# A change to a kernel

A Trainium2 kernel in raw Bass. Each change is traced through the code before it is run; then its result is given, and at the end why.

## The inputs

From the reference program:

~~~python
kernel_name = 'mk_adaln_ffn_d2_seqx_r4_fc2c5a'
~~~

The reference program's inputs, by name, type and shape:

~~~text
x: float32 [128, 64, 256]
cond_1024: float32 [128, 256]
L0_cond_W: float32 [256, 512]
L0_cond_b: float32 [256]
L0_cond_alpha: float32 [256]
L0_ffn_clip_x: float32 [1]
L0_ffn_clip_down: float32 [1]
L0_ffn_w_gate: float32 [704, 256]
L0_ffn_w_up: float32 [704, 256]
L0_ffn_w_down: float32 [256, 704]
L1_cond_w_q: float32 [256, 256]
L1_cond_b_q: float32 [256]
L1_cond_w_k: float32 [256, 256]
L1_cond_b_k: float32 [256]
L1_cond_w_v: float32 [256, 256]
L1_cond_b_v: float32 [256]
L1_cond_w_o: float32 [256, 256]
L1_cond_b_o: float32 [256]
L1_cond_w_f1: float32 [256, 1024]
L1_cond_b_f1: float32 [1024]
L1_cond_w_f2: float32 [1024, 256]
L1_cond_b_f2: float32 [256]
L1_cond_w_ada: float32 [256, 1536]
L1_cond_b_ada: float32 [1536]
L1_ffn_weight: float32 [256, 256]
L1_ffn_bias: float32 [256]
~~~

## The kernel

This version passes the check below. Parts that the changes do not touch are left out, as marked.

~~~python
import math
from contextlib import ExitStack
import numpy as np
import concourse.bass as bass
from concourse import mybir
F32 = mybir.dt.float32
BF16 = mybir.dt.bfloat16
I32 = mybir.dt.int32
ALU = mybir.AluOpType
ACT = mybir.ActivationFunctionType
AX = mybir.AxisListType
P = 128
B, T, D = 128, 64, 256
C = D // P
ROWS = B * T
# ... lines 16 to 19 left out
HEADS, HD = 16, 16
PAIRS = HEADS // 2
NG = 16
GR = ROWS // NG
GT = GR // P
GB = GR // T
# ... lines 26 to 32 left out
CLIP = math.atanh(MAX_TANH)
LN_EPS = 1e-6
FP6_MAX = 7.5
def _beta(a, b):
    return math.exp(math.lgamma(a) + math.lgamma(b) - math.lgamma(a + b))
TO_HEADS = _beta(HD / 2, 0.5) / _beta(D / 2, 0.5)
# ... lines 39 to 49 left out
    def wait(self, back=0):
# ... lines 51 to 58 left out
    def sb(self, name, shape, dt=F32):
        return self.ctx.enter_context(self.nc.sbuf_tensor(self.prefix + name, shape, dt))
    def ps(self, name, shape, dt=F32):
        return self.ctx.enter_context(self.nc.psum_tensor(self.prefix + name, shape, dt))
# ... lines 63 to 69 left out
def prepare(nc, dr, k):
    ctx = ExitStack()
    with ctx:
# ... lines 73 to 99 left out
        loaded = {n: m.sem("ld_" + n) for n in
                  ("w0", "cond", "small", "rows", "gate", "down", "mx", "f1", "f2", "ada", "keep")}
# ... lines 102 to 115 left out
        def _(sp):
            sp.dma_start(w0[:, :, :], dr["L0_cond_W"].rearrange("(c p) n -> p c n", p=P)).then_inc(loaded["w0"], 16)
            sp.dma_start(cond[:, :], dr["cond_1024"]).then_inc(loaded["cond"], 16)
            sp.dma_start(f1[:, :, :], dr["L1_cond_w_f1"].rearrange("(c p) n -> p c n", p=P)).then_inc(loaded["f1"], 16)
            sp.dma_start(ff[:, :, 0:D], dr["L1_cond_w_f2"].rearrange("(c p) n -> p c n", p=P)).then_inc(loaded["f2"], 16)
            for v, w in enumerate(("L0_ffn_w_gate", "L0_ffn_w_up")):
                sp.dma_start(wg[:, v, 0:IC - 1, :], dr[w][0:(IC - 1) * P, :].rearrange("(c p) n -> p c n", p=P)).then_inc(loaded["gate"], 16)
                sp.dma_start(wg[0:INNER - (IC - 1) * P, v, IC - 1, :], dr[w][(IC - 1) * P:INNER, :]).then_inc(loaded["gate"], 16)
            sp.dma_start(wd[:, :, :], dr["L0_ffn_w_down"].rearrange("(c p) n -> p c n", p=P)).then_inc(loaded["down"], 16)
            sp.dma_start(wmx[:, :, :], dr["L1_ffn_weight"].rearrange("(c p) n -> p c n", p=P)).then_inc(loaded["mx"], 16)
# ... lines 126 to 132 stand in the diff
            with nc.allow_non_contiguous_dma(reason="256 values, once"):
                sp.dma_start(k["d_dram"].rearrange("(c p) -> p c", p=P), dcol[:, :]).then_inc(stored, 16)
            sp.wait_ge(stored, 16)
# ... lines 136 to 142 stand in the diff
                return dr[name].rearrange("(a n) -> a n", a=1).broadcast_to([P, n])
            with nc.allow_non_contiguous_dma(reason="vectors of a few hundred values, once"):
                act.dma_start(k["b0"][:, :], dr["L0_cond_b"].rearrange("(c p) -> p c", p=P)).then_inc(loaded["small"], 16)
                act.dma_start(k["leak"][:, :], dr["L0_cond_alpha"].rearrange("(c p) -> p c", p=P)).then_inc(loaded["small"], 16)
                act.dma_start(b1c[:, :], dr["L1_cond_b_f1"].rearrange("(c p) -> p c", p=P)).then_inc(loaded["small"], 16)
                act.dma_start(badat[:, :], dr["L1_cond_b_ada"].rearrange("(c p) -> p c", p=P)).then_inc(loaded["small"], 16)
            for v, at in enumerate((2, 5)):
                act.dma_start(badag[:, v, :], row("L1_cond_b_ada", 6 * D)[:, at * D:(at + 1) * D]).then_inc(loaded["rows"], 16)
            for i, b in enumerate(("L1_cond_b_q", "L1_cond_b_k", "L1_cond_b_v")):
                act.dma_start(k["bqkv"][:, i * D:(i + 1) * D], row(b, D)).then_inc(loaded["rows"], 16)
            for name, b in (("bo", "L1_cond_b_o"), ("b2", "L1_cond_b_f2"), ("bmx", "L1_ffn_bias")):
                act.dma_start(k[name][:, :], row(b, D)).then_inc(loaded["rows"], 16)
            for i, b in enumerate(("L0_ffn_clip_x", "L0_ffn_clip_down")):
                act.dma_start(k["clips"][:, i:i + 1], row(b, 1)).then_inc(loaded["rows"], 16)
            act.wait_ge(loaded["rows"], 10 * 16)
# ... lines 158 to 168 left out
        def _(dve):
# ... lines 170 to 172 left out
            for a in range(2):
                c.do(nc.vector.tensor_reduce(out=k["mask"][:, a:a + 1],
                                             in_=k["ident"][:, :].rearrange("p (g a d) -> p g a d", a=2, d=HD)[:, :, a, :],
                                             axis=AX.XY, op=ALU.add))
            dve.wait_ge(loaded["small"], 4 * 16)
# ... lines 178 to 190 left out
            dve.wait_ge(loaded["gate"], 4 * 16)
# ... lines 192 to 201 left out
            dve.wait_ge(loaded["down"], 16)
# ... lines 203 to 210 left out
            dve.wait_ge(loaded["mx"], 16)
# ... lines 212 to 223 left out
            for v in range(2):
                for cc in range(C):
                    evac(11 + 2 * v + cc, k["wgt"][:, v, cc, :], pH[2 * v + cc][:, 0:IC * P])
# ... lines 227 to 231 left out
            for j in range(8):
                v, cc = (0, 1, 3, 4)[j // 2], j % 2
                dve.wait_ge(tr_done, 18 + j // 4)
                nc.vector.tensor_scalar(k["adat"][:, j // 2, cc, :], pA[2 + j // 4][:, (j % 4) * P:(j % 4 + 1) * P],
                                        badat[:, C * v + cc:C * v + cc + 1], 1.0 if v in (1, 4) else 0.0,
                                        ALU.add, ALU.add).then_inc(evac_done, 1)
            dve.wait_ge(tr_done, 20)
            dve.wait_ge(loaded["rows"], 10 * 16)
            nc.vector.tensor_tensor(gout[:, :, :], pA[0][:, :].rearrange("p (v n) -> p v n", v=2), badag[:, :, :], ALU.add).then_inc(g_ready, 1)
        @block.tensor
        def _(pe):
            pe.wait_ge(ident_ready, 2)
            pe.wait_ge(loaded["w0"], 16)
            for half in range(2):
                for ic in range(2 * half, 2 * half + 2):
                    for oc in range(C):
                        at = (ic - 2 * half) * D + oc * P
                        last = nc.tensor.transpose(pA[half][:, at:at + P], w0[:, oc, ic * P:(ic + 1) * P], k["ident"][:, :])
                last.then_inc(tr_done, 1)
            pe.wait_ge(loaded["cond"], 16)
            for cc in range(C):
                last = nc.tensor.transpose(pA[2][:, cc * P:(cc + 1) * P], cond[:, cc * P:(cc + 1) * P], k["ident"][:, :])
            last.then_inc(tr_done, 1)
            pe.wait_ge(loaded["f1"], 16)
            pe.wait_ge(evac_done, 3)
            for j in range(4):
                if j >= 2:
                    pe.wait_ge(f1t_ready, j - 1)
                for f in range(2):
                    for rc in range(C):
                        at = f * D + rc * P
                        last = nc.tensor.transpose(pA[j % 2][:, at:at + P], f1[:, rc, (2 * j + f) * P:(2 * j + f + 1) * P], k["ident"][:, :])
                last.then_inc(tr_done, 1)
            pe.wait_ge(loaded["f2"], 16)
# ... lines 266 to 279 left out
            for v in range(2):
                for cc in range(C):
                    for j in range(IC):
                        last = nc.tensor.transpose(pH[2 * v + cc][:, j * P:(j + 1) * P], wgq[:, v, j, cc * P:(cc + 1) * P], k["identb"][:, :])
# ... lines 284 to 286 left out
            for j in range(IC):
                n = min(P, INNER - j * P)
                for rc in range(C):
                    at = (j % 3) * D + rc * P
                    last = nc.tensor.transpose(pH[j // 3][0:n, at:at + P], wdq[:, rc, j * P:j * P + n], k["identb"][:, :])
            last.then_inc(tr_done, 1)
            pe.wait_ge(q_ready, 3)
            for cc in range(C):
                for rc in range(C):
                    last = nc.tensor.transpose(pA[3][:, cc * D + rc * P:cc * D + (rc + 1) * P], wmq[:, rc, cc * P:(cc + 1) * P], k["ident"][:, :])
            last.then_inc(tr_done, 1)
            pe.wait_ge(loaded["ada"], 16)
            pe.wait_ge(evac_done, 15)
            for j in range(8):
                v, cc = (0, 1, 3, 4)[j // 2], j % 2
                for kc in range(C):
                    last = nc.tensor.matmul(pA[2 + j // 4][:, (j % 4) * P:(j % 4 + 1) * P],
                                            wada[:, kc, v * D + cc * P:v * D + (cc + 1) * P], k["condt"][:, kc, :],
# ... lines 305 to 307 left out
            for v, at in enumerate((2, 5)):
                for kc in range(C):
                    last = nc.tensor.matmul(pA[0][:, v * D:(v + 1) * D], k["condt"][:, kc, :],
                                            wada[:, kc, at * D:(at + 1) * D], start=(kc == 0), stop=(kc == C - 1))
# ... lines 312 to 324 left out
def recurrence(nc, dr, k):
    U = 8
    NI = T // U
    H = U // 2
    ctx = ExitStack()
    with ctx:
# ... lines 331 to 355 left out
        def _(sp):
            def load(half, at):
                sp.dma_start(xrow[:, half * H:(half + 1) * H, :], dr["x"][:, bass.ds(at, H), :]).then_inc(x_loaded[half], 16)
            def turn(i, last):
                for half in range(2):
                    if not last:
                        sp.wait_ge(x_turned, i * U + (half + 1) * H)
                        load(half, (i + 1) * U + half * H)
                    for c in range(C):
                        sp.wait_ge(h_ready[c], i * U + (half + 1) * H + 1)
                    sp.dma_start(k["hs"][:, bass.ds(i * 2 + half, 1), :, :].rearrange("p g c r -> p (g c) r"),
                                 hring[:, :, half * H:(half + 1) * H, :].rearrange("p c t b -> p c (t b)")).then_inc(h_stored[half], 16)
            for half in range(2):
                load(half, half * H)
# ... lines 370 to 372 left out
            for half in range(2):
                sp.wait_ge(h_stored[half], 16 * NI)
# ... lines 375 to 410 left out
        def _(act):
# ... lines 412 to 421 left out
            for c in range(C):
                nc.scalar.activation(hring[:, c, U - 1, :], k["condt"][:, c, :], ACT.Copy).then_inc(h_ready[c], 1)
# ... lines 424 to 439 left out
        def _(dve):
# ... lines 441 to 471 left out
            for c in range(C):
                dve.wait_ge(h_ready[c], T + 1)
            nc.vector.tensor_reduce(out=hmax[:, 0:1], in_=hring[:, :, U - 1, :], axis=AX.XY, op=ALU.max,
                                    apply_absolute_value=True).then_inc(max_step, 1)
            dve.wait_ge(max_step, T)
# ... lines 477 to 480 left out
def hidden_slots(k):
    own, hs = k["own"], k["hs"]
    turned = hs[:, :, :, :].rearrange("p g c r -> p (g c r)")
    size = IC * GR
# ... lines 485 to 492 left out
def hidden(nc, dr, k):
    ctx = ExitStack()
    with ctx:
        m = Mem(nc, ctx, "a_")
        rounded = m.sb("rounded", [P, 2, C, GR])
        xq = m.sb("xq", [P, 3, C, GR], BF16)
        silu = m.sb("silu", [P, 4, GR])
# ... lines 500 to 502 left out
        pg = [m.ps(f"pg{i}", [P, GR]) for i in range(4)]
        pu = [m.ps(f"pu{i}", [P, GR]) for i in range(4)]
# ... lines 505 to 539 left out
        def _(pe):
# ... lines 541 to 543 left out
            for g in range(NG):
                pe.wait_ge(xq_ready, g + 1)
                for j in range(IC):
# ... lines 547 to 549 left out
                    for v, ps in enumerate((pg, pu)):
                        for cc in range(C):
                            last = nc.tensor.matmul(ps[n % NB][:, :], k["wgt"][:, v, cc, j * P:(j + 1) * P],
                                                    xq[:, g % 3, cc, :], start=(cc == 0), stop=(cc == C - 1))
# ... lines 554 to 557 left out
        def _(act):
            nc.scalar.activation(k["csig"][:, :], k["clips"][:, :], ACT.Sigmoid).then_inc(sig, 1)
            nc.scalar.preload_act_table(ACT.Silu)
            def round_to(g):
                if g >= 2:
                    act.wait_ge(xq_ready, g - 1)
                nc.scalar.activation(rounded[:, g % 2, :, :], k["hs"][:, g, :, :], ACT.Copy,
                                     bias=ROUND, scale=k["xinv"][:, 0:1]).then_inc(rounded_ready, 1)
            def whole(g):
# ... lines 567 to 572 left out
                nc.scalar.activation(xq[:, g % 3, :, :], rounded[:, g % 2, :, :], ACT.Copy, bias=-ROUND).then_inc(xq_ready, 1)
# ... lines 574 to 578 left out
            for g in range(NG):
                for j in range(IC):
# ... lines 581 to 584 left out
                    nc.scalar.activation(silu[:, n % 4, :], pg[n % NB][:, :], ACT.Silu, scale=k["wxscale"][:, j:j + 1]).then_inc(silu_ready, 1)
# ... lines 586 to 590 left out
        def _(dve):
# ... lines 592 to 611 left out
            def half_max(g, half):
                dve.wait_ge(hid_ready, g * IC + (half + 1) * HC)
                nc.vector.tensor_reduce(out=part[:, 2 * g + half:2 * g + half + 1], in_=place[g][:, half * HC:(half + 1) * HC, :],
# ... lines 615 to 637 left out
def ffn(nc, dr, k):
    ctx = ExitStack()
    with ctx:
        m = Mem(nc, ctx, "b_")
        hq = m.sb("hq", [P, 2, IC, GR], BF16)
# ... lines 643 to 646 left out
        mvt = m.sb("mvt", [P, T, 2])
        pd = [m.ps(f"pd{i}", [P, GR]) for i in range(4)]
        pm = m.ps("pm", [P, 2, T])
# ... lines 650 to 672 left out
        def _(sp):
            def load(n):
                if n >= 2:
                    sp.wait_ge(xout_ready, 2 * (n - 1))
                sp.dma_start(xin[:, n % 2, :, :], steps(dr["x"], order[n])).then_inc(x_loaded[n % 2], 16)
# ... lines 678 to 693 left out
        def _(pe):
            for n in range(NG):
                pe.wait_ge(hq_ready, NQ * (n + 1))
                for half in range(2):
                    at = 2 * n + half
                    if at >= 4:
                        pe.wait_ge(down_read, at - 3)
                    for r in range(2):
                        rows = slice((2 * half + r) * P, (2 * half + r + 1) * P)
                        for j in range(IC):
                            w = min(P, INNER - j * P)
                            last = nc.tensor.matmul(pd[at % 4][:, r * D:(r + 1) * D], hq[0:w, n % 2, j, rows], k["wdt"][0:w, j, :],
                                                    start=(j == 0), stop=(j == IC - 1))
                    last.then_inc(down_ready, 1)
            pe.wait_ge(aggr, T)
            for v in range(2):
                for h in range(2):
                    last = nc.tensor.matmul(pm[h * T:(h + 1) * T, v, :], mvt[:, :, v], k["ident"][:, :].rearrange("p (m h) -> p h m", h=2)[:, h, :],
# ... lines 712 to 714 left out
        def _(act):
            for n, g in enumerate(order):
                if g in SPILLED:
                    act.wait_ge(hid_loaded[SPILLED.index(g)], 16)
                for q in range(NQ):
                    pair = place[g][:, 2 * q:2 * q + 2, :]
                    nc.scalar.activation(pair, pair, ACT.Copy, bias=ROUND, scale=k["hinv"][:, 0:1]).then_inc(level_ready, 1)
        @block.gpsimd
        def _(pool):
            for n in range(NG):
                for half in range(2):
                    pool.wait_ge(down_read, 2 * n + half + 1)
                    if half == 0:
# ... lines 728 to 730 left out
                    pool.tensor_tensor(xout[:, n % 2, 2 * half:2 * half + 2, :], scaled[:, half, :, :],
                                       xin[:, n % 2, 2 * half:2 * half + 2, :], ALU.add).then_inc(xout_ready, 1)
        @block.vector
        def _(dve):
# ... lines 735 to 744 left out
            def scale_rows(n, half):
                dve.wait_ge(down_ready, 2 * n + half + 1)
                if n >= 1:
                    dve.wait_ge(xout_ready, 2 * (n - 1) + half + 1)
                nc.vector.tensor_tensor(scaled[:, half, :, :], pd[(2 * n + half) % 4][:, :].rearrange("p (r d) -> p r d", r=2),
# ... lines 750 to 785 left out
def norm_scales(nc, k, prefix):
    N = ROWS // P
    ctx = ExitStack()
    with ctx:
        m = Mem(nc, ctx, prefix)
        v = {n: m.sb(n, [P, N]) for n in ("m2", "n2", "lg", "n", "rn", "th", "om", "d", "w", "lw", "wm", "at", "s", "vs", "lv", "r")}
# ... lines 792 to 796 left out
        def _(act):
# ... lines 798 to 801 left out
            c.add(nc.scalar.activation(v["n"][:, :], v["lg"][:, :], ACT.Exp, scale=0.5))
            c.add(nc.scalar.activation(v["rn"][:, :], v["lg"][:, :], ACT.Exp, scale=-0.5))
# ... lines 804 to 807 left out
            c.add(nc.scalar.activation(v["r"][:, :], v["lv"][:, :], ACT.Exp, scale=-0.5))
        @block.vector
        def _(dve):
# ... lines 811 to 814 left out
            c.do(nc.vector.tensor_scalar(k["sq"][:, :, 0], t["m2"], float(D), None, ALU.mult))
            c.add(nc.vector.tensor_scalar(k["sq"][:, :, 1], k["sq"][:, :, 0], -1.0, 1.0, ALU.mult, ALU.add))
            nc.vector.tensor_scalar(t["n2"], k["sq"][:, :, 0], EPS * EPS, None, ALU.max).then_inc(norm_sq_ready, 1)
# ... lines 818 to 828 left out
            c.do(nc.vector.scalar_tensor_tensor(t["at"], t["lw"], 0.5, t["d"], ALU.mult, ALU.mult))
            c.do(nc.vector.tensor_tensor(t["s"], t["at"], t["rn"], ALU.mult))
# ... lines 831 to 836 left out
class PoolScalars:
# ... lines 838 to 858 left out
    def clip_scale(self, out, sq, tmp, done):
        self.ts(tmp, sq, EPS * EPS, 0.0, ALU.max, ALU.add)
# ... lines 861 to 883 left out
def row_group(ap, g):
    return ap.rearrange("b t d -> (b t) d")[bass.ds(g * GR, GR), :].rearrange("(j p) d -> p j d", p=P)
def gate_rows(ap, g, half):
    return ap[bass.ds(g * GB, GB), :].rearrange("(j h) d -> h j d", h=2)[half:half + 1, :, :].broadcast_to([T, GT, D])
# ... lines 888 to 903 left out
def attention(nc, dr, k):
    ctx = ExitStack()
    with ctx:
        m = Mem(nc, ctx, "t_")
        QKV = 3 * D
        VW = 2 * HD + 2
        xf = m.sb("xf", [P, GT, D])
        xhat = m.sb("xhat", [P, GT, D])
        utm = m.sb("utm", [P, C, GR])
        ut = m.sb("ut", [P, C, GR])
        usq = utm
        ones = m.sb("ones", [P, 1])
        y = m.sb("y", [P, GT, QKV])
# ... lines 917 to 926 stand in the diff
        yo = m.sb("yo", [P, GT, D])
        a = m.sb("a", [P, GT, D])
        gb = m.sb("gb", [P, GT, D])
        xb = m.sb("xb", [P, GT, D])
        x1 = m.sb("x1", [P, GT, D])
        junk2 = m.sb("junk2", [P, D], BF16)
        junk3 = m.sb("junk3", [P, D], BF16)
        junk4 = m.sb("junk4", [P, D], BF16)
        stats = m.sb("stats", [P, GT, 6])
        NH = GT * 3 * HEADS
        hsum = m.sb("hsum", [P, NH + 3 * GT])
        rnh = m.sb("rnh", [P, NH + 3 * GT])
        sb = m.sb("sb", [P, 3 * GT])
        fac = m.sb("fac", [P, 3 * GT, HEADS])
        eps2 = m.sb("eps2", [P, 1])
        sc = {n: m.sb("s_" + n, [P, GT]) for n in ("lu", "ru", "su", "yn2", "ly", "ry", "sy", "an2", "xa", "la", "rn", "n", "e", "l1", "inv", "ld", "iden",
                                                    "num", "den", "th", "k", "A", "B")}
        S = {n: t[:, :] for n, t in sc.items()}
        fA = m.ps("fA", [P, 1024])
        fB = m.ps("fB", [P, 1024])
        bk = [m.ps(f"bk{i}", [P, 512]) for i in range(4)]
        un2 = bk[3][:, 508:512]
        names = ("xf_loaded", "xb_loaded", "gb_loaded", "qbd_loaded", "x1_stored", "pool_start", "const_ready", "pool_tail", "act_tail", "act_u", "act_y",
                 "xhat_ready", "xt_ready", "utm_ready", "ut_ready", "usq_ready", "un_ready", "su_ready", "qkv_ready",
                 "y_ready", "ysq_ready", "hs_ready", "tot_ready", "lnh_ready", "rn_ready", "sb_ready", "fac_ready", "qk_ready",
                 "vbd_ready", "qkt_ready", "qts_ready", "kpar_ready", "score_ready", "exp_ready", "pv_ready", "rden_ready",
                 "o_ready", "otp_ready", "ot_ready", "yop_ready", "yo_ready", "yn_ready", "sy_ready", "a_ready", "an_ready",
                 "xa_ready", "den_ready", "mob_ready", "ab_ready", "x1_ready", "bst_ready", "mv_ready")
        s = {n: m.sem(n) for n in names}
        block = ctx.enter_context(nc.Block())
        NT = NG + 2
        def stages(i):
# ... lines 959 to 961 left out
        def ada(v, c, g):
            return k["adat"][:, v, c, g * GB:(g + 1) * GB].unsqueeze(2).broadcast_to([P, GB, T])
        def by_batch(x):
            return x.rearrange("p (b t) -> p b t", t=T)
        @block.sync
        def _(sp):
# ... lines 968 to 972 left out
            for i in range(NT):
                head, front, mid, tail = stages(i)
# ... lines 975 to 979 left out
                    sp.dma_start(k["x1"][:, (i - 2) * GT:(i - 1) * GT, :], x1[:, :, :]).then_inc(s["x1_stored"], 16)
                if mid:
                    if i >= 2:
                        sp.wait_ge(s["a_ready"], (i - 1) * GT)
                    sp.dma_start(xb[:, :, :], row_group(k["x_dram"], i - 1)).then_inc(s["xb_loaded"], 16)
                    for h in range(2):
                        sp.dma_start(gb[h * T:(h + 1) * T, :, :], gate_rows(k["g_dram"][0], i - 1, h)).then_inc(s["gb_loaded"], 16)
                if front:
# ... lines 988 to 994 stand in the diff
            start = Chain(pool, s["pool_start"])
            for t, v in ((eps2[:, :], EPS * EPS), (ones[:, :], 1.0), (vbd[:, :, :, :, :], 0.0), (qbd[:, :, :, :], 0.0)):
                start.add(pool.memset(t, v))
            start.wait()
            for h in range(2):
                start.add(pool.memset(vbd[h * T:(h + 1) * T, :, :, :, 2 * HD + h], 1.0))
            start.wait()
            pool.memset(sc["e"][:, 0:1], 0.0).then_inc(s["const_ready"], 1)
# ... lines 1003 to 1021 left out
            def gate_step(i):
# ... lines 1023 to 1032 left out
                ps.tt(S["den"], k["sq"][:, g * GT:(g + 1) * GT, 0], S["th"], ALU.mult)
# ... lines 1034 to 1037 left out
                ps.tt(S["k"], S["k"], k["sq"][:, g * GT:(g + 1) * GT, 1], ALU.mult)
# ... lines 1039 to 1046 left out
            for i in range(NT):
                head, front, mid, tail = stages(i)
                if head:
# ... lines 1050 to 1052 left out
                if front:
# ... lines 1054 to 1056 left out
                    for j in range(GT):
                        pool.tensor_tensor(qk[:, j, :].rearrange("p (h d) -> p h d", d=HD), y[:, j, 0:2 * D].rearrange("p (h d) -> p h d", d=HD),
                                           fac[:, 3 * j:3 * j + 2, :].rearrange("p q h -> p (q h)").unsqueeze(2).broadcast_to([P, 2 * HEADS, HD]),
                                           ALU.mult).then_inc(s["qk_ready"], 1)
                if head:
                    modulate(i + 1)
                    clip_u(i + 1)
                if mid:
# ... lines 1065 to 1067 left out
        def _(pe):
            def turn_x(g):
# ... lines 1070 to 1072 left out
                for c in range(C):
                    for j in range(GT):
                        last = nc.tensor.transpose(fA[:, c * GR + j * P:c * GR + (j + 1) * P], xhat[:, j, c * P:(c + 1) * P], k["ident"][:, :])
                last.then_inc(s["xt_ready"], 1)
            def sum_u(g):
                if g >= 1:
                    pe.wait_ge(s["act_u"], 2 * g - 1)
                    pe.wait_ge(s["kpar_ready"], g * 2 * C)
                pe.wait_ge(s["usq_ready"], (g + 1) * C)
                for j in range(GT):
                    for c in range(C):
                        last = nc.tensor.matmul(un2[:, j:j + 1], usq[:, c, j * P:(j + 1) * P], ones[:, :], start=(c == 0), stop=(c == C - 1))
# ... lines 1085 to 1099 stand in the diff
                    if e == 0:
# ... lines 1101 to 1109 stand in the diff
                    if j == 0:
                        pe.wait_ge(s["ut_ready"], (i + 1) * C)
                    if j == 1 and i >= 2:
                        pe.wait_ge(s["yo_ready"], (i - 1) * C)
                    if j >= 2:
                        pe.wait_ge(s["y_ready"], i * GT + (j - 1))
                    dst = (fA, fB)[j % 2]
                    for w0, w1 in ((0, 512), (512, QKV)):
                        for c in range(C):
                            last = nc.tensor.matmul(dst[:, w0:w1], ut[:, c, j * P:(j + 1) * P], k["wqkv"][:, c, w0:w1],
                                                    start=(c == 0), stop=(c == C - 1))
                    last.then_inc(s["qkv_ready"], 1)
                def turn_qk(b):
                    if b == 2 * C - 1:
                        pe.wait_ge(s["act_u"], 2 * i + 1)
                    for j in range(GT):
                        last = nc.tensor.transpose(bk[b][:, j * P:(j + 1) * P], qk[:, j, b * P:(b + 1) * P], k["ident"][:, :])
# ... lines 1127 to 1140 stand in the diff
                    if mid:
                        pe.wait_ge(s["exp_ready"], i * GB)
                    for b in range(C):
                        turn_qk(b)
                if mid:
                    pe.wait_ge(s["o_ready"], i * GT)
                    if front:
                        pe.wait_ge(s["y_ready"], (i + 1) * GT)
                    for c in range(C):
                        for j in range(GT):
                            last = nc.tensor.transpose(fB[:, c * GR + j * P:c * GR + (j + 1) * P], o[:, j, c * P:(c + 1) * P], k["ident"][:, :])
                        last.then_inc(s["otp_ready"], 1)
                if front:
                    for b in range(C, 2 * C):
                        turn_qk(b)
                if mid:
                    pe.wait_ge(s["ot_ready"], i * C)
                    for j in range(GT):
                        for c in range(C):
                            last = nc.tensor.matmul(fB[:, j * D:(j + 1) * D], ot[:, c, j * P:(j + 1) * P], k["wo"][:, c, :],
# ... lines 1161 to 1163 left out
                if head:
# ... lines 1165 to 1171 left out
        def _(act):
# ... lines 1173 to 1180 left out
            def norms_u(g):
# ... lines 1182 to 1184 left out
                c = Chain(act, s["act_u"], 2 * g)
                c.do(nc.scalar.activation(S["lu"], un2, ACT.Ln, bias=eps2[:, 0:1]))
                c.add(nc.scalar.activation(S["ru"], S["lu"], ACT.Exp, scale=-0.5))
            def turn(i):
                head, front, mid, tail = stages(i)
                def square_y(j):
                    act.wait_ge(s["y_ready"], i * GT + (j + 1))
                    if i >= 1 or j >= 2:
# ... lines 1193 to 1202 stand in the diff
                    for j in range(GT):
                        act.wait_ge(s["a_ready"], g * GT + (j + 1))
                        if i >= 3 or j:
                            act.wait_ge(s["an_ready"], g * GT + j)
                        nc.scalar.activation(junk3[:, :], a[:, j, :], ACT.Square, accum_out=sc["an2"][:, j:j + 1]).then_inc(s["an_ready"], 1)
                def tanh_parts():
                    act.wait_ge(s["an_ready"], (g + 1) * GT)
                    if g >= 1:
                        act.wait_ge(s["mob_ready"], g)
                    c.do(nc.scalar.activation(S["la"], S["an2"], ACT.Ln, bias=eps2[:, 0:1]))
                    c.add(nc.scalar.activation(S["rn"], S["la"], ACT.Exp, scale=-0.5))
                    c.do(nc.scalar.activation(S["n"], S["la"], ACT.Exp, scale=0.5))
                    c.do(nc.scalar.activation(S["e"], S["n"], ACT.Exp, scale=-2.0))
                    c.do(nc.scalar.activation(S["l1"], S["e"], ACT.Ln, bias=ones[:, 0:1]))
                    c.add(nc.scalar.activation(S["inv"], S["l1"], ACT.Exp, scale=-1.0))
                def inverse():
                    act.wait_ge(s["den_ready"], g + 1)
                    c.do(nc.scalar.activation(S["ld"], S["den"], ACT.Ln))
                    c.add(nc.scalar.activation(S["iden"], S["ld"], ACT.Exp, scale=-1.0))
                def scaled_a():
# ... lines 1223 to 1226 left out
                    for j in range(GT):
                        nc.scalar.activation(x1[:, j, :], a[:, j, :], ACT.Copy, scale=sc["B"][:, j:j + 1]).then_inc(s["ab_ready"], 1)
                for e in range(GB):
                    if mid:
                        exponentials(e)
                    if front and e < GT:
# ... lines 1233 to 1238 left out
                        inverse()
                    if front and e == 5:
                        act.wait_ge(s["tot_ready"], i + 1)
                        nc.scalar.activation(rnh[:, :], hsum[:, :], ACT.Ln, bias=eps2[:, 0:1]).then_inc(s["lnh_ready"], 1)
                        act.wait_ge(s["lnh_ready"], i + 1)
                        nc.scalar.activation(rnh[:, :], rnh[:, :], ACT.Exp, scale=-0.5).then_inc(s["rn_ready"], 1)
                    if tail and e == 6:
                        scaled_a()
# ... lines 1247 to 1253 stand in the diff
                        for par in range(2):
                            nc.scalar.activation(kpar[:, cc, :, par, :], by_batch(bk[C + cc][:, :]), ACT.Copy,
                                                 scale=k["mask"][:, par:par + 1]).then_inc(s["kpar_ready"], 1)
                if head:
                    squares_u(i + 1)
                if mid:
                    for j in range(GT):
                        act.wait_ge(s["yo_ready"], (i - 1) * C + (j // 2 + 1))
# ... lines 1262 to 1264 left out
                if head:
                    norms_u(i + 1)
                if mid:
# ... lines 1268 to 1272 left out
                    cy.add(nc.scalar.activation(S["ry"], S["ly"], ACT.Exp, scale=-0.5))
# ... lines 1274 to 1278 left out
        def _(dve):
            dve.wait_ge(s["const_ready"], 1)
            def modulate(g):
# ... lines 1282 to 1285 left out
                for c in range(C):
                    nc.vector.tensor_tensor(by_batch(utm[:, c, :]), by_batch(fA[:, c * GR:(c + 1) * GR]), ada(1, c, g), ALU.mult).then_inc(s["utm_ready"], 1)
            def turn(i):
                head, front, mid, tail = stages(i)
                def gated():
# ... lines 1291 to 1297 left out
                    for j in range(GT):
# ... lines 1299 to 1301 left out
                        nc.vector.tensor_tensor_reduce(out=junk4[:, :], in0=a[:, j, :], in1=xb[:, j, :], scale=1.0, scalar=0.0,
                                                       op0=ALU.mult, op1=ALU.add, accum_out=sc["xa"][:, j:j + 1]).then_inc(s["xa_ready"], 1)
                def product(j):
                    dst = (fA, fB)[j % 2]
                    if j == 0:
                        dve.wait_ge(s["su_ready"], i + 1)
                        if mid:
# ... lines 1309 to 1311 left out
                def head_norms(j):
                    dve.wait_ge(s["ysq_ready"], i * GT + (j + 1))
                    nc.vector.tensor_reduce(out=hsum[:, j * 3 * HEADS:(j + 1) * 3 * HEADS], in_=ysq[:, j % 2, :].rearrange("p (h d) -> p h d", d=HD),
                                            axis=AX.X, op=ALU.add).then_inc(s["hs_ready"], 1)
                def output(j):
                    ps = bk[2 + j % 2][:, 0:PAIRS * VW].rearrange("p (q w) -> p q w", w=VW)
                    dve.wait_ge(s["pv_ready"], (i - 1) * GB + 2 * (j + 1))
                    nc.vector.reciprocal(rden[:, j % 2, :, :], ps[:, :, 2 * HD:VW]).then_inc(s["rden_ready"], 1)
                    dve.wait_ge(s["rden_ready"], (i - 1) * GT + (j + 1))
                    nc.vector.tensor_tensor(o[:, j, :].rearrange("p (q a d) -> p q a d", a=2, d=HD),
                                            ps[:, :, 0:2 * HD].rearrange("p q (a d) -> p q a d", a=2),
                                            rden[:, j % 2, :, :].unsqueeze(3).broadcast_to([P, PAIRS, 2, HD]), ALU.mult).then_inc(s["o_ready"], 1)
# ... lines 1324 to 1336 left out
                if front:
# ... lines 1338 to 1340 left out
                if front:
# ... lines 1342 to 1345 left out
                if mid:
                    output(0)
                if front:
# ... lines 1349 to 1353 left out
                if mid:
                    output(1)
                if front:
# ... lines 1357 to 1361 left out
                if head:
                    modulate(i + 1)
                if mid:
# ... lines 1365 to 1367 left out
                if mid:
                    output(3)
                if front:
                    for c in range(C):
                        dve.wait_ge(s["qkt_ready"], i * (2 * C) + (c + 1))
                        if i >= 1 and c == 0:
                            dve.wait_ge(s["qbd_loaded"], i * (4 * 16))
                        nc.vector.tensor_copy(qt[:, c, :], bk[c][:, :]).then_inc(s["qts_ready"], 1)
                    for a_ in range(2):
                        for h in range(2):
                            r, w = slice(h * T, (h + 1) * T), slice(a_ * T, (a_ + 1) * T)
                            if a_ == 0 and h == 0:
                                dve.wait_ge(s["fac_ready"], i + 1)
                                if mid:
                                    dve.wait_ge(s["pv_ready"], i * GB)
                            nc.vector.tensor_tensor(vbd[w, :, h, :, a_ * HD:(a_ + 1) * HD],
                                                    y[r, :, 2 * D:].rearrange("p j (q a d) -> p j q a d", a=2, d=HD)[:, :, :, a_, :],
                                                    fac[r, :, :].rearrange("p (j v) (q a) -> p j v q a", v=3, a=2)[:, :, 2, :, a_].unsqueeze(3).broadcast_to([T, GT, PAIRS, HD]),
                                                    ALU.mult).then_inc(s["vbd_ready"], 1)
                if mid:
                    for c in range(C):
# ... lines 1389 to 1392 left out
                        nc.vector.scalar_tensor_tensor(yo[:, 2 * c:2 * c + 2, :], fB[:, c * 512:(c + 1) * 512].rearrange("p (j d) -> p j d", j=2), FROM_HEADS,
# ... lines 1394 to 1399 left out
def mlp(nc, dr, k, out):
    ctx = ExitStack()
    with ctx:
# ... lines 1403 to 1405 left out
        ut = m.sb("ut", [P, C, GR])
# ... lines 1407 to 1417 left out
        xdt = m.sb("xdt", [P, C, GR])
# ... lines 1419 to 1425 left out
        adg = m.sb("adg", [P, 2, C, GB])
# ... lines 1427 to 1429 left out
        S = {n: t[:, :] for n, t in sc.items()}
# ... lines 1431 to 1457 left out
        def _(sp):
            def load(g):
                sp.dma_start(xf[:, :, :], x1_group(g)).then_inc(s["xf_loaded"], 16)
            def turn(i):
                head, front, mid, quant, tail = stages(i)
# ... lines 1463 to 1465 left out
                if front:
# ... lines 1467 to 1469 left out
                    for h in range(2):
                        sp.dma_start(gb[h * T:(h + 1) * T, :, :], gate_rows(k["g_dram"][1], i, h)).then_inc(s["gb_loaded"], 16)
# ... lines 1472 to 1482 left out
        def _(pool):
# ... lines 1484 to 1499 left out
            def turn(i):
                head, front, mid, quant, tail = stages(i)
# ... lines 1502 to 1504 left out
                if mid:
# ... lines 1506 to 1517 left out
                if front:
# ... lines 1519 to 1530 left out
                if head:
                    clip_u(i + 1)
                if front:
# ... lines 1534 to 1541 left out
        def _(pe):
            def turn_x(g):
# ... lines 1544 to 1547 left out
                for c in range(C):
                    for j in range(GT):
                        last = nc.tensor.transpose(fT[:, c * GR + j * P:c * GR + (j + 1) * P], xhat[:, j, c * P:(c + 1) * P], k["ident"][:, :])
# ... lines 1551 to 1557 left out
            def turn(i):
                head, front, mid, quant, tail = stages(i)
                if tail:
# ... lines 1561 to 1563 left out
                    for c in range(C):
                        for j in range(GT):
                            last = nc.tensor.transpose(fM[:, c * GR + j * P:c * GR + (j + 1) * P], xd[:, j, c * P:(c + 1) * P], k["ident"][:, :])
                    last.then_inc(s["xdp_ready"], 1)
                if front:
# ... lines 1569 to 1571 left out
                for j in range(GT):
                    if head and j == 2:
                        turn_x(i + 1)
                    if front:
# ... lines 1576 to 1586 left out
                if head:
# ... lines 1588 to 1593 left out
        def _(act):
            nc.scalar.preload_act_table_set("natural_log_exp_and_others")
            act.wait_ge(s["const_ready"], 1)
            def norm(g):
# ... lines 1598 to 1601 left out
                for j in range(GT):
                    nc.scalar.activation(xhat[:, j, :], xf[:, j, :], ACT.Identity, bias=stf[:, j, 1:2], scale=stf[:, j, 0:1]).then_inc(s["xhat_ready"], 1)
            def modulate(g):
# ... lines 1605 to 1608 left out
                for c in range(C):
                    for b in range(GB):
                        last = nc.scalar.activation(ut[:, c, b * T:(b + 1) * T], fT[:, c * GR + b * T:c * GR + (b + 1) * T], ACT.Identity,
                                                    bias=adg[:, 0, c, b:b + 1], scale=adg[:, 1, c, b:b + 1])
                last.then_inc(s["ut_ready"], 1)
            def norms_u(g):
# ... lines 1615 to 1617 left out
                for c in range(C):
                    nc.scalar.activation(ur[:, 2 * c:2 * c + 2, :], fT[:, c * 512:(c + 1) * 512].rearrange("p (j d) -> p j d", j=2), ACT.Copy).then_inc(s["ur_ready"], 1)
# ... lines 1620 to 1623 left out
            def turn(i):
                head, front, mid, quant, tail = stages(i)
                if tail:
                    act.wait_ge(s["xdp_ready"], i - 2)
                    for c in range(C):
                        nc.scalar.activation(xdt[:, c, :], fM[:, c * GR:(c + 1) * GR], ACT.Copy).then_inc(s["xdt_ready"], 1)
                if head:
                    norm(i + 1)
                if mid:
# ... lines 1633 to 1638 left out
                    nc.scalar.activation(S["e"], S["n"], ACT.Exp, scale=-2.0).then_inc(s["e_ready"], 1)
                if head:
                    modulate(i + 1)
                    norms_u(i + 1)
                if front:
# ... lines 1644 to 1653 left out
        def _(dve):
# ... lines 1655 to 1658 left out
            def gather(g):
                if from_turn(g, 1):
                    dve.wait_ge(s["ut_ready"], g)
                nc.vector.tensor_copy(adg[:, :, :, :], k["adat"][:, 2:4, :, bass.ds(g * GB, GB)]).then_inc(s["adg_ready"], 1)
            def turn(i):
                head, front, mid, quant, tail = stages(i)
# ... lines 1665 to 1681 left out
                if mid:
                    nc.vector.tensor_copy(xs[:, :, :], k["sq"][:, bass.ds((i - 1) * GT, GT), :]).then_inc(s["xs_ready"], 1)
# ... lines 1684 to 1688 left out
                    for j in range(GT):
# ... lines 1690 to 1692 left out
                        nc.vector.tensor_tensor_reduce(out=junk[3][:, :], in0=a[:, j, :], in1=xb[:, j, :], scale=1.0, scalar=0.0,
                                                       op0=ALU.mult, op1=ALU.add, accum_out=sc["xa"][:, j:j + 1]).then_inc(s["xa_ready"], 1)
                if head:
                    gather(i + 1)
                if front:
# ... lines 1698 to 1702 left out
                    for j in range(GT):
# ... lines 1704 to 1706 left out
                        nc.vector.tensor_tensor_reduce(out=junk[4][:, :], in0=prod[:, j, D:], in1=ur[:, j, :], scale=1.0, scalar=0.0,
# ... lines 1708 to 1720 left out
                if front:
# ... lines 1722 to 1738 left out
def build(nc, dr, out):
    ctx = ExitStack()
    with ctx:
        def keep(name, shape, dt=F32):
            return ctx.enter_context(nc.sbuf_tensor("k_" + name, shape, dt))
        N = ROWS // P
        k = {
            "ident": keep("ident", [P, P]),
            "bqkv": keep("bqkv", [P, 3 * D]), "bo": keep("bo", [P, D]), "b2": keep("b2", [P, D]), "bmx": keep("bmx", [P, D]),
            "bg": keep("bg", [P, 2 * D]),
            "bb": keep("bb", [P, 1]),
            "wqkv": keep("wqkv", [P, C, 3 * D]), "wo": keep("wo", [P, C, D]),
            "w12g": keep("w12g", [P, C, 2 * D]),
            "wmt": keep("wmt", [P, C, D]),
            "adat": keep("adat", [P, 4, C, B]),
            "mask": keep("mask", [P, 2]),
            "mv": keep("mv", [P, N, 2]), "sq": keep("sq", [P, N, 2]), "ln": keep("ln", [P, N, 2]),
            "g_dram": nc.dram_tensor("g_rows", (2, B, D), F32, kind="Internal").ap(),
            "d_dram": nc.dram_tensor("d_scales", (D,), F32, kind="Internal").ap(),
            "hid_dram": nc.dram_tensor("hidden_rows", (len(SPILLED), P, IC, GR), F32, kind="Internal").ap(),
            "x_dram": nc.dram_tensor("x_rows", (B, T, D), F32, kind="Internal").ap(),
        }
        with ExitStack() as layer0:
# ... lines 1762 to 1772 left out
            prepare(nc, dr, k)
            with nc.sbuf_tensor("k_hs", [P, NG, C, GR], F32) as hs:
                k["hs"] = hs
                recurrence(nc, dr, k)
                with nc.sbuf_tensor("k_own", [P, 5, IC, GR], F32) as own:
                    k["own"] = own
                    hidden(nc, dr, k)
                    ffn(nc, dr, k)
        norm_scales(nc, k, "n1_")
        with nc.sbuf_tensor("k_x1", [P, N, D], F32) as x1:
            k["x1"] = x1
            attention(nc, dr, k)
            norm_scales(nc, k, "n2_")
            mlp(nc, dr, k, out)
_INS = ["x", "cond_1024", "L0_cond_W", "L0_cond_b", "L0_cond_alpha", "L0_ffn_clip_x", "L0_ffn_clip_down", "L0_ffn_w_gate",
        "L0_ffn_w_up", "L0_ffn_w_down", "L1_cond_w_q", "L1_cond_b_q", "L1_cond_w_k", "L1_cond_b_k", "L1_cond_w_v", "L1_cond_b_v",
        "L1_cond_w_o", "L1_cond_b_o", "L1_cond_w_f1", "L1_cond_b_f1", "L1_cond_w_f2", "L1_cond_b_f2", "L1_cond_w_ada",
        "L1_cond_b_ada", "L1_ffn_weight", "L1_ffn_bias"]
def kernel(**inputs):
# ... lines 1792 to 1796 left out
    arrays, dr = {}, {}
    for name in _INS:
        a = _np.ascontiguousarray(inputs[name])
        arrays[f"in_{name}_dram"] = a
        dr[name] = nc.dram_tensor(f"in_{name}_dram", a.shape, _mybir.dt.from_np(a.dtype), kind="ExternalInput").ap()
    out = nc.dram_tensor("out_0_dram", (B, T, D), F32, kind="ExternalOutput").ap()
    build(nc, dr, out)
    r = _run(nc, [arrays], core_ids=[0])
    return r.results[0]["out_0_dram"]
~~~

## The check

Each version is built for the chip and then run in the instruction-level simulator with its race detector on. The run must end, and the outputs must be finite and agree with the reference within bounds. A version can fail by a data race, a semaphore race, a deadlock, NaN or inf, wrong values, a read of memory that it has not written, or a refusal by the build. The simulator fills memory that was never written with NaN and refuses most reads of bytes that still belong to an earlier tile.

## Change 1, to the kernel above

~~~diff
--- before.py
+++ after.py
@@ -126,7 +126,8 @@
             sp.dma_start(wada[:, :, :], dr["L1_cond_w_ada"].rearrange("(c p) n -> p c n", p=P)).then_inc(loaded["ada"], 16)
             for i, w in enumerate(("L1_cond_w_q", "L1_cond_w_k", "L1_cond_w_v")):
                 sp.dma_start(k["wqkv"][:, :, i * D:(i + 1) * D], dr[w].rearrange("(c p) n -> p c n", p=P)).then_inc(loaded["keep"], 16)
-            sp.dma_start(k["wo"][:, :, :], dr["L1_cond_w_o"].rearrange("(c p) n -> p c n", p=P)).then_inc(loaded["keep"], 16)
+            for q in range(4):
+                sp.dma_start(k["wo"][32 * q:32 * (q + 1), :, :], dr["L1_cond_w_o"][64 * q:64 * (q + 1), :].rearrange("(w r) n -> r w n", w=2)).then_inc(loaded["keep"], 16)
             sp.wait_ge(g_ready, 1)
             sp.dma_start(k["g_dram"].rearrange("v b d -> b v d"), gout[:, :, :]).then_inc(g_stored, 16)
             sp.wait_ge(dsum_ready, 1)
@@ -136,7 +137,7 @@
             sp.dma_start(k["dscale"][:, :], k["d_dram"].rearrange("(a n) -> a n", a=1).broadcast_to([P, D])).then_inc(stored, 16)
             sp.wait_ge(stored, 32)
             sp.wait_ge(g_stored, 16)
-            sp.wait_ge(loaded["keep"], 64)
+            sp.wait_ge(loaded["keep"], 7 * 16)
         @block.scalar
         def _(act):
             def row(name, n):
@@ -917,10 +918,10 @@
         ysq = m.sb("ysq", [P, 2, QKV])
         qk = m.sb("qk", [P, GT, 2 * D])
         qt = m.sb("qt", [P, C, GR])
-        qbd = m.sb("qbd", [P, C, 4, GR])
+        qbd = m.sb("qbd", [P, C, 2, GR])
         kpar = m.sb("kpar", [P, C, GB, 2, T])
         vbd = m.sb("vbd", [P, GT, 2, PAIRS, VW])
-        pt = m.sb("pt", [P, 2, 2 * D])
+        pt = m.sb("pt", [P, 2, 2, 2 * D])
         rden = m.sb("rden", [P, 2, PAIRS, 2])
         o = m.sb("o", [P, GT, D])
         ot = m.sb("ot", [P, C, GR])
@@ -988,7 +989,7 @@
                     sp.wait_ge(s["qts_ready"], (i + 1) * C)
                     for p in range(4):
                         r = slice(32 * p, 32 * p + 32)
-                        sp.dma_start(qbd[r, :, p, :], qt[r, :, :]).then_inc(s["qbd_loaded"], 16)
+                        sp.dma_start(qbd[r, :, p % 2, :], qt[r, :, :]).then_inc(s["qbd_loaded"], 16)
             sp.wait_ge(s["x1_stored"], 16 * NG)
         @block.gpsimd
         def _(pool):
@@ -1085,15 +1086,19 @@
                 last.then_inc(s["un_ready"], 1)
             def turn(i):
                 head, front, mid, tail = stages(i)
-                def scores(e):
-                    if e == 0:
+                def scores(f):
+                    if f == 0:
                         pe.wait_ge(s["qbd_loaded"], i * (4 * 16))
                         pe.wait_ge(s["kpar_ready"], i * (2 * C))
-                    if e >= 2:
-                        pe.wait_ge(s["exp_ready"], (i - 1) * GB + (e - 1))
-                    for c in range(C):
-                        last = nc.tensor.matmul(bk[e % 2][:, c * 4 * T:(c + 1) * 4 * T], kpar[:, c, e, :, :].rearrange("p a t -> p (a t)"),
-                                                qbd[:, c, :, e * T:(e + 1) * T], start=True, stop=True)
+                    if f >= 1:
+                        pe.wait_ge(s["exp_ready"], (i - 1) * GB + 2 * f)
+                    for h in range(2):
+                        for c in range(C):
+                            for half in range(2):
+                                r = slice(half * T, (half + 1) * T)
+                                at = h * D + c * P
+                                last = nc.tensor.matmul(bk[half][:, at:at + P], kpar[r, c, 2 * f + h, :, :].rearrange("p a t -> p (a t)"),
+                                                        qbd[r, c, :, (2 * f + h) * T:(2 * f + h + 1) * T], start=True, stop=True)
                     last.then_inc(s["score_ready"], 1)
                 def values(e):
                     j, h = e // 2, e % 2
@@ -1101,9 +1106,10 @@
                         pe.wait_ge(s["vbd_ready"], i * 4)
                     if h == 0 and j >= 2:
                         pe.wait_ge(s["o_ready"], (i - 1) * GT + (j - 1))
-                    pe.wait_ge(s["exp_ready"], (i - 1) * GB + (e + 1))
+                    pe.wait_ge(s["exp_ready"], (i - 1) * GB + 2 * (j + 1))
                     for p in range(PAIRS):
-                        last = nc.tensor.matmul(bk[2 + j % 2][h * T:(h + 1) * T, p * VW:(p + 1) * VW], pt[:, e % 2, p * T:(p + 1) * T],
+                        w, half, at = p % 2, (p % 4) // 2, h * D + p // 4 * P + p % 2 * T
+                        last = nc.tensor.matmul(bk[2 + j % 2][w * T:(w + 1) * T, (h * 4 + p // 2) * VW:(h * 4 + p // 2 + 1) * VW], pt[:, j % 2, half, at:at + T],
                                                 vbd[:, j, h, p, :], start=True, stop=True)
                     last.then_inc(s["pv_ready"], 1)
                 def products(j):
@@ -1127,14 +1133,15 @@
                     last.then_inc(s["qkt_ready"], 1)
                 if front:
                     products(0)
-                for e in range(GB + 1):
-                    if mid and e < GB:
-                        scores(e)
-                    if mid and e >= 1:
-                        values(e - 1)
-                    if front and e < GT - 1:
-                        products(e + 1)
-                    if head and e == 5:
+                for f in range(GT + 1):
+                    if mid and f < GT:
+                        scores(f)
+                    if front and f < GT - 1:
+                        products(f + 1)
+                    if mid and f >= 1:
+                        values(2 * f - 2)
+                        values(2 * f - 1)
+                    if head and f == 3:
                         turn_x(i + 1)
                 if front:
                     pe.wait_ge(s["qk_ready"], (i + 1) * GT)
@@ -1193,10 +1200,10 @@
                         act.wait_ge(s["hs_ready"], i * GT + (j - 1))
                     nc.scalar.activation(ysq[:, j % 2, :], y[:, j, :], ACT.Square).then_inc(s["ysq_ready"], 1)
                 def exponentials(e):
-                    act.wait_ge(s["score_ready"], (i - 1) * GB + (e + 1))
-                    if e >= 2:
-                        act.wait_ge(s["pv_ready"], (i - 1) * GB + (e - 1))
-                    nc.scalar.activation(pt[:, e % 2, :], bk[e % 2][:, :], ACT.Exp, scale=1.0 / math.sqrt(HD)).then_inc(s["exp_ready"], 1)
+                    act.wait_ge(s["score_ready"], (i - 1) * GT + (e // 2 + 1))
+                    if e >= 4:
+                        act.wait_ge(s["pv_ready"], (i - 1) * GB + 2 * (e // 2 - 1))
+                    nc.scalar.activation(pt[:, (e // 2) % 2, e % 2, :], bk[e % 2][:, :], ACT.Exp, scale=1.0 / math.sqrt(HD)).then_inc(s["exp_ready"], 1)
                 g = i - 2
                 c = Chain(act, s["act_tail"], 8 * g)
                 def norms_a():
@@ -1247,7 +1254,7 @@
                 if mid:
                     for cc in range(C):
                         act.wait_ge(s["otp_ready"], (i - 1) * C + (cc + 1))
-                        nc.scalar.activation(ot[:, cc, :], fB[:, cc * GR:(cc + 1) * GR], ACT.Copy).then_inc(s["ot_ready"], 1)
+                        nc.scalar.activation(ot[:, :, :].rearrange("p w (j h t) -> p h j w t", h=2, t=T)[:, cc, :, :, :], fB[:, cc * GR:(cc + 1) * GR].rearrange("p (j w t) -> p j w t", w=2, t=T), ACT.Copy).then_inc(s["ot_ready"], 1)
                 if front:
                     for cc in range(C):
                         act.wait_ge(s["qkt_ready"], i * (2 * C) + (C + cc + 1))
~~~

### Trace

1. Hunks in order.
   - `wo` load: one DMA becomes four, with a new row order, on `loaded["keep"]`.
   - The `keep` wait goes from 64 to 112.
   - `qbd` shrinks to `[P, C, 2, GR]` and `pt` grows to `[P, 2, 2, 2*D]`.
   - The `qbd` DMA destination slot becomes `p % 2`.
   - `scores` runs per batch pair f, over 64-row halves, into `bk[0]` and `bk[1]`. `score_ready` now gets 4 increments a turn.
   - `values` has a new wait, new `pt` indices, and new output rows and columns in `bk[2 + j%2]`.
   - The PE loop has 5 trips, with `products` ahead of `values` and `turn_x` at f == 3.
   - `exponentials` has new waits and a new `pt` slot.
   - The `ot` copy is permuted.

2. Counts for `keep`. There are three `wqkv` DMAs and four `wo` DMAs, 7 × 16 = 112, which equals the new wait. The old 64 was 4 × 16, so no other increment is implied. For q=3 the source is rows 192..255, viewed `[32, 2, 256]`, and the destination is partitions 96..127. All 128 partitions and both chunks are written: `wo[32q+r, w] = W[64q+32w+r]`.

3. Space. `qbd` goes from 16 KiB to 8 KiB per partition and `pt` from 4 KiB to 8 KiB. The net is minus 4 KiB.

4. Does the smaller `qbd` keep its zeros? Rows 0-31 go to slot 0, 32-63 to slot 1, 64-95 to slot 0 and 96-127 to slot 1. Within each 64-row half the blocks are diagonal. Other bytes hold the memset 0.0, which names the whole tile. Overwriting waits on `qts_ready`, which follows `turn_qk` on PE, which follows this turn's scores in PE order. Closed.

5. Score contents. For half=1, c=1, slot s, contraction runs over rows 64..127. Slot s holds rows 64+32s.., which is pair p = 4c + 2·half + s. The kpar operand is masked by head parity, so output partitions are (a, tk). The output columns are h·256 + c·128 + s·64 + tq. The four (h, c) pieces cover 0..511 of each bank, so the whole-bank Exp reads only written data. Operand shapes are lhsT `[64,128]`, rhs `[64,2,64]`, out `[128,128]`, with start partitions 0 and 64, which the Trainium skill's tensor-engine page allows.

6. Do two row tiles share a bank? The Trainium skill's PSUM page warns that writes from different row tiles into one bank collide. Half 0 always goes to `bk[0]` and half 1 to `bk[1]`, so they do not meet. Every score has start=True and nothing accumulates across matmuls, so the cleared bits do no harm. The one increment sits on the last matmul; the tensor-engine page states that matmuls complete in program order even when tiled, so `score_ready` covers both banks.

7. Bank reuse on scores.
   - f=0 has no exp wait. The last readers of `bk[0]` and `bk[1]` are the `qt` copies of turn i-1. `qts_ready` precedes the DMA, and `qbd_loaded >= i*64` is waited on; four DMAs of 16 a turn make all 64·i necessary.
   - At i=16, fronts 0..15 give 1024 = 16·64.
   - f=1 waits exp `+2`, f=2 `+4`, f=3 `+6`, so both banks have been read.
   - `turn_qk(0)` and `turn_qk(1)` wait `exp_ready i*GB`, all eight.

8. `exponentials` at turn i.
   - e=0,1 wait score 4(i-1)+1; e=2,3 wait +2; e=6,7 wait +4.
   - Slots are (e//2)%2. e=4,5 rewrite slot 0 and wait `pv_ready` +2, which is `values(0)` and `values(1)`. e=6,7 wait +4.
   - For e=0..3 the last readers are the previous turn's values, before this turn's scores on PE; the score wait covers them.

9. `values` contents. For p=6: w=0, half=1, at = h·256 + 128 + 0. Step 5 gives c=1, half=1, s=0, so p = 4+2+0 = 6, matching. For p=3: half=1, s=1, c=0, at = h·256 + 64, matching. The wait is exp 2(j+1), which covers both halves of pair j. Output rows are w·64 and the column block is h·4 + p//2. The two values of a pair fill 8·34 = 272 columns on all 128 rows. `output(j)` waits pv 2(j+1), so both are done.

10. Does `output` still divide correctly? Each column block carries its own two denominators in columns 2HD and 2HD+1, from the ones in `vbd`. So `rden` matches by block. `o` now has partition (w, tq) and column (h, p//2, a, d).

11. Transposes and `ot`. `o[:, j, c*P:(c+1)*P]` is batch half h=c, and its transpose puts rows (p//2, a, d) against columns (w, tq). The copy writes `ot[:, w, (j h t)]` at h=cc from `(j w t)`. Both sides are `[128, 4, 2, 64]`, three free dims. Row r of chunk w is feature 64(r//32) + 32w + r%32, exactly the `wo` row of step 2. Token order j·128 + h·64 + t is batch 2j+h, as before. PE waits `ot_ready i*C`, so both copies are in before any chunk is read. Copy cc=0 writes both chunks, but `otp_ready` follows the previous turn's products with `ot` on PE.

12. Other users of `wo` could sit in lines left out. The printed use is the output product, with c matching the new chunk.

13. Banks `bk[2]` and `bk[3]`. `values` j=2 waits o +1 and j=3 waits o +2. For j=0 and j=1, `kpar_ready i*(2*C)` in `scores(0)` covers the earlier kpar readers. The `un2` read in `bk[3]` precedes this turn's Exp on ACT, and `values(2)` waits on four of those. The w=0 and w=1 writes use disjoint column tiles of one bank, which the PSUM page permits.

14. Can the PE loop lock?
    - f=1: `scores(1)` needs Exp 0 and 1. If the left-out ACT lines square y between the Exps, Exp 1 needs y tile 0, from `products(0)`, already issued.
    - f=2: `scores(2)` needs Exp 3, which could need y tile 2. `products(2)` ran at f=1, waiting only on y tile 0. DVE's `output(0)` needs `values(0)` and `values(1)`, also at f=1. So this does not close on itself.
    - `products(3)` now stands behind Exp 3, later than before. It would lock if DVE takes tile 3 before a head sum that the third square waits for. The DVE order in lines 1338-1361 is left out. In the old code, `output(1)` already needed Exp 3, so those sums precede `output(1)`; nothing printed puts tile 3 ahead of them.

15. f=3: `scores(3)` needs Exp 5, which stands before ACT's `tot_ready` wait at e == 5. `values(4)` and `values(5)` need Exp 5 and `output(0)`. Then `turn_x` releases DVE's `modulate`. Even if the totals came after `modulate`, no cycle arises. f=4 needs Exp 7 and o +2, and `output(1)` hangs on f=2 only. At i=0, with mid false, `products(1)` to `products(3)` and `turn_x` still run.

16. Weighing. Layout, waits and banks agree throughout. The riskiest new access is the pair of row-tiled score writes, closed by `bk[half]` together with the exp wait of `2 * f`. What remains is the unseen DVE order behind `products(3)`, a possible hang. The forecast is a pass.

Verdict before the run: it passes the check (chance of passing: 87 in 100).

### Result

The version passed the check. It also gave the right result on a Trainium2 chip.

## Why change 1 passed

A near version failed with a data race:

~~~text
PsumBankConflict: PSUM bank conflict (core 0): Activation READ(t_sq) and the earlier PE WRITE(t_sq) both use PSUM bank 4, partitions 0-31, and nothing orders them: the earlier instruction is PE instruction #1611 and engine Activation is only synchronized with PE instructions through #1604.
Prior Instruction I-5202 :  PE Matmult out=[dt.float32@t_sq_set+384:[[1024, 128], [1, 128]]] in=[dt.float32@t_qbd_set+2112:[[4096, 64], [512, 2], [1, 64]], dt.float32@t_kpar_set+1152:[[2048, 64], [1, 128]]] start_tensor_calc=True stop_tensor_calc=True tile_size=(64, 128) tile_position=(0, 0) 
[cut]
~~~

From that version to this one (the hunks that bear on the fault; 3 others are left out):

~~~diff
--- before.py
+++ after.py
@@ -946,6 +946,5 @@
         fA = m.ps("fA", [P, 1024])
         fB = m.ps("fB", [P, 1024])
-        sq = m.ps("sq", [P, 2, 512])
-        bk = [sq[:, 0, :], sq[:, 1, :]] + [m.ps(f"bk{i}", [P, 512])[:, :] for i in range(2, 4)]
+        bk = [m.ps(f"bk{i}", [P, 512]) for i in range(4)]
         un2 = bk[3][:, 508:512]
         names = ("xf_loaded", "xb_loaded", "gb_loaded", "qbd_loaded", "x1_stored", "pool_start", "const_ready", "pool_tail", "act_tail", "act_u", "act_y",
@@ -1088,16 +1087,17 @@
             def turn(i):
                 head, front, mid, tail = stages(i)
-                def scores(e):
-                    if e == 0:
+                def scores(f):
+                    if f == 0:
                         pe.wait_ge(s["qbd_loaded"], i * (4 * 16))
                         pe.wait_ge(s["kpar_ready"], i * (2 * C))
-                    if e >= 2:
-                        pe.wait_ge(s["exp_ready"], (i - 1) * GB + (e - 1))
-                    for c in range(C):
-                        for half in range(2):
-                            r = slice(half * T, (half + 1) * T)
-                            at = (e % 2) * D + c * P
-                            last = nc.tensor.matmul(sq[:, half, at:at + P], kpar[r, c, e, :, :].rearrange("p a t -> p (a t)"),
-                                                    qbd[r, c, 2 * half:2 * half + 2, e * T:(e + 1) * T], start=True, stop=True)
+                    if f >= 1:
+                        pe.wait_ge(s["exp_ready"], (i - 1) * GB + 2 * f)
+                    for h in range(2):
+                        for c in range(C):
+                            for half in range(2):
+                                r = slice(half * T, (half + 1) * T)
+                                at = h * D + c * P
+                                last = nc.tensor.matmul(bk[half][:, at:at + P], kpar[r, c, 2 * f + h, :, :].rearrange("p a t -> p (a t)"),
+                                                        qbd[r, c, :, (2 * f + h) * T:(2 * f + h + 1) * T], start=True, stop=True)
                     last.then_inc(s["score_ready"], 1)
                 def values(e):
@@ -1134,12 +1134,13 @@
                 if front:
                     products(0)
-                for e in range(GB + 1):
-                    if mid and e < GB:
-                        scores(e)
-                    if mid and e >= 1:
-                        values(e - 1)
-                    if front and e < GT - 1:
-                        products(e + 1)
-                    if head and e == 5:
+                for f in range(GT + 1):
+                    if mid and f < GT:
+                        scores(f)
+                    if front and f < GT - 1:
+                        products(f + 1)
+                    if mid and f >= 1:
+                        values(2 * f - 2)
+                        values(2 * f - 1)
+                    if head and f == 3:
                         turn_x(i + 1)
                 if front:
@@ -1200,8 +1201,8 @@
                     nc.scalar.activation(ysq[:, j % 2, :], y[:, j, :], ACT.Square).then_inc(s["ysq_ready"], 1)
                 def exponentials(e):
-                    act.wait_ge(s["score_ready"], (i - 1) * GB + (e + 1))
-                    if e >= 2:
-                        act.wait_ge(s["pv_ready"], (i - 1) * GB + (e - 1))
-                    nc.scalar.activation(pt[:, e % 2, :].rearrange("p (w n) -> p w n", w=2), sq[:, :, (e % 2) * D:(e % 2 + 1) * D], ACT.Exp, scale=1.0 / math.sqrt(HD)).then_inc(s["exp_ready"], 1)
+                    act.wait_ge(s["score_ready"], (i - 1) * GT + (e // 2 + 1))
+                    if e >= 4:
+                        act.wait_ge(s["pv_ready"], (i - 1) * GB + 2 * (e // 2 - 1))
+                    nc.scalar.activation(pt[:, (e // 2) % 2, e % 2, :], bk[e % 2][:, :], ACT.Exp, scale=1.0 / math.sqrt(HD)).then_inc(s["exp_ready"], 1)
                 g = i - 2
                 c = Chain(act, s["act_tail"], 8 * g)
~~~

The place that could most easily have broken is the reuse of `bk[0]` and `bk[1]`. Every `scores(f)` now writes both banks, one per 64-row half, and both Exps of that pair read them.

Two lines keep this right. `pe.wait_ge(s["exp_ready"], (i - 1) * GB + 2 * f)` holds the next pair until both Exps of the previous one are done. `act.wait_ge(s["score_ready"], (i - 1) * GT + (e // 2 + 1))` follows an increment on the last of eight matmuls.

The near version put each batch's scores in one column half of both banks and waited only `if e >= 2`, for the Exp two batches back. Its message names a PE write at `t_sq_set+384`. With `kpar` offset 1152 (c=1, e=1) and `qbd` offset 2112, that is `scores(1)`. Nothing held it behind the Exp of batch 0 (likely the Activation read, which the cut message does not print), which reads columns 0 to 255 of the same banks.

The columns are disjoint, but the rule goes by bank and quadrant. The message states it, and the Trainium skill's PSUM page agrees that disjoint columns of a bank still collide. That page also supports `bk[half]`: different row tiles must not write one bank together.

The trace in hindsight. Step 7 decides it: f=1, 2 and 3 wait for exp counts +2, +4 and +6, so both Exps of the previous pair have read their banks before PE rewrites them. Step 6 adds that each row tile keeps its own bank. Recounted: `keep` is 7 × 16 = 112, space is 8 KiB less plus 4 KiB more, and p=6 maps to c=1, half=1, s=0.

Steps 12 and 14 rested on left-out lines: other uses of `wo`, and the DVE order behind `products(3)`. The pass settles both for the simulator; the correct result on the chip shows no hang or wrong product there.

To carry over. When matmul outputs are re-split so that one step writes several PSUM banks, check for each bank and quadrant that the next step's write waits for every earlier reader of any column in it, and that different row tiles of one tiling mode do not write it together.
